# Spill rows for dropped adjacency cells in place of a bounds check, and a later wait for the adjacency scatter in the layer loop

A Trainium2 kernel in raw Bass, reviewed for correctness before it was run.

## The reference

~~~python
import numpy as np
import jax
import jax.numpy as jnp
def _softmax(x, axis=-1):
    return jax.nn.softmax(x, axis=axis)
def _gelu(x):
    return jax.nn.gelu(x, approximate=True)
def _silu(x):
    return jax.nn.silu(x)
def _sigmoid(x):
    return jax.nn.sigmoid(x)
def _layernorm(x, axis=-1, eps=1e-05):
    m = jnp.mean(x, axis=axis, keepdims=True)
    v = jnp.var(x, axis=axis, keepdims=True)
    return (x - m) / jnp.sqrt(v + eps)
def _scatter_add(tgt, idx, src, axis=0):
    return tgt.at[idx].add(src)
def _segment_sum(src, seg, n):
    return jax.ops.segment_sum(src, seg, n)
kernel_name = 'mk_gnn_preln_d4_gnn_r8_87a4b0'
def setup_inputs(seed: int=0):
    np.random.seed(seed)
    _w = jnp.asarray
    def _rec_inputs():
        import jax
        import jax.numpy as jnp
        _gk = jax.random.key(seed)
        x = -0.000202 + 1 * jax.random.normal(jax.random.fold_in(_gk, 1), (12500, 64), jnp.float32)
        _s = jax.random.randint(jax.random.fold_in(_gk, 2), (100000,), 0, 12500, jnp.int32)
        _d = jax.random.randint(jax.random.fold_in(_gk, 3), (100000,), 0, 12500, jnp.int32)
        _loop = jnp.arange(12500, dtype=jnp.int32)
        src = jnp.concatenate([_s, _d, _loop])
        dst = jnp.concatenate([_d, _s, _loop])
        _o = jnp.argsort(dst, stable=True)
        src = src[_o]
        dst = dst[_o]
        edge_attr_32 = -5.16925e-05 + 1.00005 * jax.random.normal(jax.random.fold_in(_gk, 12), (212500, 32), jnp.float32)
        edge_weight = jax.random.uniform(jax.random.fold_in(_gk, 14), (212500,), jnp.float32, 0.0, 0.999999)
        node_vec1 = 0.0014194 + 1.00024 * jax.random.normal(jax.random.fold_in(_gk, 15), (12500, 1), jnp.float32)
        return (x, src, dst, edge_attr_32, edge_weight, node_vec1)
    x, src, dst, edge_attr_32, edge_weight, node_vec1 = _rec_inputs()
    def _L0_gnn_setup():
        import jax, jax.numpy as jnp
        import numpy as np
        N_NODES = 12500
        N_EDGES = 200000
        IN_CH = 64
        OUT_CH = 64
        key = jax.random.key(seed)
        ks = jax.random.split(key, 8)
        x = jax.random.normal(ks[0], (N_NODES, IN_CH), dtype=jnp.float32)
        edge_index = jax.random.randint(ks[1], (2, N_EDGES), 0, N_NODES, dtype=jnp.int64)
        edge_weight = jax.random.uniform(ks[2], (N_EDGES,), dtype=jnp.float32)
        s1 = 1.0 / np.sqrt(IN_CH)
        s2 = 1.0 / np.sqrt(2 * IN_CH)
        pool_w = jax.random.uniform(ks[3], (IN_CH, IN_CH), minval=-s1, maxval=s1, dtype=jnp.float32)
        pool_b = jax.random.uniform(ks[4], (IN_CH,), minval=-s1, maxval=s1, dtype=jnp.float32)
        final_w = jax.random.uniform(ks[5], (OUT_CH, 2 * IN_CH), minval=-s2, maxval=s2, dtype=jnp.float32)
        final_b = jax.random.uniform(ks[6], (OUT_CH,), minval=-s2, maxval=s2, dtype=jnp.float32)
        coef = jnp.float32(0.5)
        return {'x': x, 'edge_index': edge_index, 'edge_weight': edge_weight, 'pool_w': pool_w, 'pool_b': pool_b, 'final_w': final_w, 'final_b': final_b, 'coef': coef}
    _L0_gnn_all = _L0_gnn_setup()
    _L0_gnn_in = {k: v for k, v in _L0_gnn_all.items() if k in ('pool_w', 'pool_b', 'final_w', 'final_b', 'coef')}
    del _L0_gnn_all
    def _L1_gnn_setup():
        import jax, jax.numpy as jnp
        import numpy as np
        N = 12500
        E = 200000
        D = 64
        L = 4
        EPS = 1e-05
        key = jax.random.key(seed)
        k = jax.random.split(key, 4)
        x = jax.random.normal(k[0], (N, D), dtype=jnp.float32)
        edge_index = jax.random.randint(k[1], (2, E), 0, N, dtype=jnp.int32)
        Ws = jax.random.normal(k[2], (L, D, D), dtype=jnp.float32) * (1.0 / np.sqrt(D))
        bs = jnp.zeros((L, D), dtype=jnp.float32)
        ln_w = jnp.ones((L, D), dtype=jnp.float32)
        ln_b = jnp.zeros((L, D), dtype=jnp.float32)
        return {'x': x, 'edge_index': edge_index, 'Ws': Ws, 'bs': bs, 'ln_w': ln_w, 'ln_b': ln_b}
    _L1_gnn_all = _L1_gnn_setup()
    _L1_gnn_in = {k: v for k, v in _L1_gnn_all.items() if k in ('Ws', 'bs', 'ln_w', 'ln_b')}
    del _L1_gnn_all
    def _L2_gnn_setup():
        import jax, jax.numpy as jnp
        import numpy as np
        N = 6250
        E = 200000
        IN_DIM = 64
        OUT_DIM = 64
        key = jax.random.key(seed)
        ks = jax.random.split(key, 8)
        mu = jax.random.normal(ks[0], (N, IN_DIM), dtype=jnp.float32)
        x = jax.random.normal(ks[1], (N, 1), dtype=jnp.float32)
        edge_index = jax.random.randint(ks[2], (2, E), 0, N, dtype=jnp.int64)
        edge_w = jax.random.uniform(ks[3], (E,), dtype=jnp.float32)
        W1 = jax.random.normal(ks[4], (OUT_DIM, 1), dtype=jnp.float32) * (1.0 / 1.0)
        W2 = jax.random.normal(ks[5], (OUT_DIM, 1), dtype=jnp.float32) * (1.0 / 1.0)
        W3 = jax.random.normal(ks[6], (OUT_DIM, IN_DIM), dtype=jnp.float32) * (1.0 / np.sqrt(IN_DIM))
        W4 = jax.random.normal(ks[7], (OUT_DIM, 3 * OUT_DIM), dtype=jnp.float32) * (1.0 / np.sqrt(3 * OUT_DIM))
        return {'mu': mu, 'x': x, 'edge_index': edge_index, 'edge_w': edge_w, 'W1': W1, 'W2': W2, 'W3': W3, 'W4': W4}
    _L2_gnn_all = _L2_gnn_setup()
    _L2_gnn_in = {k: v for k, v in _L2_gnn_all.items() if k in ('W1', 'W2', 'W3', 'W4')}
    del _L2_gnn_all
    def _L3_gnn_setup():
        import jax, jax.numpy as jnp
        import numpy as np
        N_NODES = 12500
        N_EDGES = 400000
        EDGE_OUT = 32
        HID = 128
        NODE_OUT = 64
        N_GRAPHS = 16
        key = jax.random.key(seed)
        ks = jax.random.split(key, 9)
        x = jax.random.normal(ks[0], (N_NODES, 64), dtype=jnp.float32)
        edge_index = jax.random.randint(ks[1], (2, N_EDGES), 0, N_NODES, dtype=jnp.int64)
        edge_attr = jax.random.normal(ks[2], (N_EDGES, EDGE_OUT), dtype=jnp.float32)
        u = jax.random.normal(ks[3], (N_GRAPHS, 1), dtype=jnp.float32)
        batch = jnp.sort(jax.random.randint(ks[4], (N_NODES,), 0, N_GRAPHS, dtype=jnp.int64))
        d_in = 3 * EDGE_OUT + 1
        W1 = jax.random.normal(ks[5], (d_in, HID), dtype=jnp.float32) / np.sqrt(d_in)
        b1 = jnp.zeros((HID,), dtype=jnp.float32)
        W2 = jax.random.normal(ks[6], (HID, NODE_OUT), dtype=jnp.float32) / np.sqrt(HID)
        b2 = jnp.zeros((NODE_OUT,), dtype=jnp.float32)
        return {'x': x, 'edge_index': edge_index, 'edge_attr': edge_attr, 'u': u, 'batch': batch, 'W1': W1, 'b1': b1, 'W2': W2, 'b2': b2}
    _L3_gnn_all = _L3_gnn_setup()
    _L3_gnn_in = {k: v for k, v in _L3_gnn_all.items() if k in ('u', 'W1', 'b1', 'W2', 'b2')}
    del _L3_gnn_all
    return {'x': x, 'src': src, 'dst': dst, 'edge_attr_32': edge_attr_32, 'edge_weight': edge_weight, 'node_vec1': node_vec1, 'L0_gnn_pool_w': _L0_gnn_in['pool_w'], 'L0_gnn_pool_b': _L0_gnn_in['pool_b'], 'L0_gnn_final_w': _L0_gnn_in['final_w'], 'L0_gnn_final_b': _L0_gnn_in['final_b'], 'L0_gnn_coef': _L0_gnn_in['coef'], 'L1_gnn_Ws': _L1_gnn_in['Ws'], 'L1_gnn_bs': _L1_gnn_in['bs'], 'L1_gnn_ln_w': _L1_gnn_in['ln_w'], 'L1_gnn_ln_b': _L1_gnn_in['ln_b'], 'L2_gnn_W1': _L2_gnn_in['W1'], 'L2_gnn_W2': _L2_gnn_in['W2'], 'L2_gnn_W3': _L2_gnn_in['W3'], 'L2_gnn_W4': _L2_gnn_in['W4'], 'L3_gnn_u': _L3_gnn_in['u'], 'L3_gnn_W1': _L3_gnn_in['W1'], 'L3_gnn_b1': _L3_gnn_in['b1'], 'L3_gnn_W2': _L3_gnn_in['W2'], 'L3_gnn_b2': _L3_gnn_in['b2']}
def reference(x, src, dst, edge_attr_32, edge_weight, node_vec1, L0_gnn_pool_w, L0_gnn_pool_b, L0_gnn_final_w, L0_gnn_final_b, L0_gnn_coef, L1_gnn_Ws, L1_gnn_bs, L1_gnn_ln_w, L1_gnn_ln_b, L2_gnn_W1, L2_gnn_W2, L2_gnn_W3, L2_gnn_W4, L3_gnn_u, L3_gnn_W1, L3_gnn_b1, L3_gnn_W2, L3_gnn_b2):
    import jax
    import jax.numpy as jnp
    def _L0_gnn_ref(x, edge_index, edge_weight, pool_w, pool_b, final_w, final_b, coef):
        import jax, jax.numpy as jnp
        import numpy as np
        N_NODES = 12500
        N_EDGES = 200000
        IN_CH = 64
        OUT_CH = 64
        src, dst = (edge_index[0], edge_index[1])
        all_src = jnp.concatenate([src, dst], axis=0)
        all_dst = jnp.concatenate([dst, src], axis=0)
        mask = all_src != all_dst
        neighbors = jnp.concatenate([x[src], x[dst]], axis=0)
        ew = jnp.concatenate([edge_weight, edge_weight], axis=0)
        edge_features = neighbors * (1.0 + coef * ew[:, None])
        pooled = jax.nn.relu(edge_features @ pool_w.T + pool_b)
        pooled = jnp.where(mask[:, None], pooled, -jnp.inf)
        agg = jax.ops.segment_max(pooled, all_dst, num_segments=x.shape[0])
        agg = jnp.maximum(agg, 0.0)
        h = jnp.concatenate([x, agg], axis=-1)
        return jax.nn.relu(h @ final_w.T + final_b)
    def _L1_gnn_ref(x, edge_index, Ws, bs, ln_w, ln_b):
        import jax, jax.numpy as jnp
        import numpy as np
        N = 12500
        E = 200000
        D = 64
        L = 4
        EPS = 1e-05
        src, dst = (edge_index[0], edge_index[1])
        n = x.shape[0]
        deg = jnp.zeros((n,), x.dtype).at[dst].add(1.0) + 1.0
        dinv = jax.lax.rsqrt(deg)
        enorm = (dinv[src] * dinv[dst])[:, None]
        self_norm = (dinv * dinv)[:, None]
        h = x
        for l in range(Ws.shape[0]):
            hw = h @ Ws[l]
            agg = jnp.zeros_like(hw).at[dst].add(enorm * hw[src])
            agg = agg + self_norm * hw + bs[l]
            mean = jnp.mean(agg)
            var = jnp.mean(jnp.square(agg - mean))
            hn = ln_w[l] * (agg - mean) * jax.lax.rsqrt(var + EPS) + ln_b[l]
            h = jax.nn.relu(hn)
        return h
    def _L2_gnn_ref(mu, x, edge_index, edge_w, W1, W2, W3, W4):
        import jax, jax.numpy as jnp
        import numpy as np
        N = 6250
        E = 200000
        IN_DIM = 64
        OUT_DIM = 64
        relu = jax.nn.relu
        n_nodes = mu.shape[0]
        h_x = relu(x @ W1.T)
        h_e = relu(edge_w[:, None] @ W2.T)
        h_mu = relu(mu @ W3.T)
        dst = edge_index[1]
        src = edge_index[0]
        cat_feat = jnp.concatenate([h_x[dst], h_e, h_mu[dst]], axis=1)
        agg = jax.ops.segment_sum(cat_feat, src, num_segments=n_nodes)
        agg = relu(agg @ W4.T)
        return relu(h_x + h_mu + agg)
    def _L3_gnn_ref(x, edge_index, edge_attr, u, batch, W1, b1, W2, b2):
        import jax, jax.numpy as jnp
        import numpy as np
        N_NODES = 12500
        N_EDGES = 400000
        EDGE_OUT = 32
        HID = 128
        NODE_OUT = 64
        N_GRAPHS = 16
        N = x.shape[0]
        row = edge_index[0]
        seg_sum = jax.ops.segment_sum(edge_attr, row, num_segments=N)
        seg_max = jax.ops.segment_max(edge_attr, row, num_segments=N)
        cnt = jax.ops.segment_sum(jnp.ones((edge_attr.shape[0], 1), edge_attr.dtype), row, num_segments=N)
        seg_mean = seg_sum / jnp.maximum(cnt, 1.0)
        seg_max = jnp.where(cnt > 0, seg_max, 0.0)
        h = jnp.concatenate([seg_sum, seg_max, seg_mean, u[batch]], axis=1)
        h = jax.nn.relu(h @ W1 + b1)
        return h @ W2 + b2
    edge_index = jnp.stack([src, dst])
    batch0 = jnp.zeros((12500,), jnp.int32)
    h = jnp.maximum(_layernorm(x, axis=-1), 0.0)
    x = x + _L0_gnn_ref(h, edge_index, edge_weight, L0_gnn_pool_w, L0_gnn_pool_b, L0_gnn_final_w, L0_gnn_final_b, L0_gnn_coef)
    h = jnp.maximum(_layernorm(x, axis=-1), 0.0)
    x = x + _L1_gnn_ref(h, edge_index, L1_gnn_Ws, L1_gnn_bs, L1_gnn_ln_w, L1_gnn_ln_b)
    h = jnp.maximum(_layernorm(x, axis=-1), 0.0)
    x = x + _L2_gnn_ref(h, node_vec1, edge_index, edge_weight, L2_gnn_W1, L2_gnn_W2, L2_gnn_W3, L2_gnn_W4)
    h = jnp.maximum(_layernorm(x, axis=-1), 0.0)
    x = x + _L3_gnn_ref(h, edge_index, edge_attr_32, L3_gnn_u, batch0, L3_gnn_W1, L3_gnn_b1, L3_gnn_W2, L3_gnn_b2)
    return x
_drawn_inputs = setup_inputs
def setup_inputs(seed=0):
    import zlib
    import numpy as np
    out = dict(_drawn_inputs(seed))
    spreads = {'L1_gnn_bs': (0.0, 0.1),
     'L1_gnn_ln_w': (1.0, 0.2),
     'L1_gnn_ln_b': (0.0, 0.1),
     'L3_gnn_b1': (0.0, 0.746),
     'L3_gnn_b2': (0.0, 0.542)}
    factors = {'L0_gnn_pool_b': 5.498, 'L0_gnn_final_b': 2.762, 'L3_gnn_u': 7.386}
    for name, (base, spread) in spreads.items():
        noise = np.random.default_rng([zlib.crc32(name.encode()), seed]).standard_normal(out[name].shape)
        drawn = base * np.exp(spread * noise) if base else spread * noise
        out[name] = jnp.asarray(drawn.astype(out[name].dtype))
    for name, factor in factors.items():
        out[name] = (out[name] * factor).astype(out[name].dtype)
    return out
~~~

## The kernel before

This version passed the check below.

Parts that the change does not touch are left out, as marked.

~~~python
import concourse.bass as bass
from concourse import mybir
from contextlib import ExitStack
F32 = mybir.dt.float32
BF16 = mybir.dt.bfloat16
U8 = mybir.dt.uint8
U16 = mybir.dt.uint16
I32 = mybir.dt.int32
ALU = mybir.AluOpType
ACT = mybir.ActivationFunctionType
AX = mybir.AxisListType
D = 64
AD = 32
P = 128
GT = 7
KC = 4
CE = KC * P
RW = D + AD + 4
C_WP, C_WN, C_DST, C_SRC = 96, 97, 98, 99
D0 = RW - D
A0 = D - AD - 4
NS = AD + 4
EW = NS + AD
BIG = 3.4028234e38
SELF = 1e33
EPS = 1e-5
LAYERS = 4
FULL = 256
NV = 7
NR = 5
def sizes(n_nodes, n_edges):
    nj = -(-n_nodes // (P * GT * 2)) * GT * 2
    tiles = -(-n_edges // (P * KC * 8)) * KC * 8
    return nj, tiles
def positive(value):
    return not isinstance(value, int) or value > 0
def gnn_kernel(nc, n_nodes, n_edges, a, out):
    NJ, TILES = sizes(n_nodes, n_edges)
    NP = NJ * P
    EP = TILES * P
    H = EP // 2
    NCH = TILES // (2 * KC)
    NIT = NCH // 4
    NG = NJ // GT
    GW = GT * D
    assert NP > n_nodes or EP == n_edges
    assert NJ <= P and NIT > NG + 1 and LAYERS * NIT == NCH
    AB = NJ + NV
    CELLS = AB * P * NP
    NOWHERE = AB * P
    NK = AB // NR
    TW = TILES // 8
    VW = -(-TILES // NV)
    assert AB % NR == 0 and AB > 2 * NIT and VW < FULL and NJ % (2 * GT) == 0 and TILES % 8 == 0 and NJ * NOWHERE < 1 << 24
    def dram(name, shape, dt):
        return nc.dram_tensor(name, shape, dt, kind="Internal").ap()
    table = dram("node_table", (NP, D), F32)
    fill = dram("fill_rows", (H, 2 * D), F32)
    rec = dram("records", (EP, RW), F32)
    runs = dram("runs", (H, 2 * D), F32)
    runs_l0 = dram("runs_l0", (H, 2 * D), F32)
    runs_e = dram("runs_e", (H, 2 * EW), F32)
    same_dst = dram("same_dst", (2, H), BF16)
    same_src = dram("same_src", (2, H), BF16)
    adj = dram("adj", (AB * P, NP), U8)
    dinv_n = dram("dinv_n", (1, NP), F32)
    ctx = ExitStack()
    with ctx:
        def sb(name, shape, dt=F32):
            return ctx.enter_context(nc.sbuf_tensor(name, shape, dt))
        sems = {}
        def sem(name):
            if name not in sems:
                sems[name] = ctx.enter_context(nc.semaphore(name))
            return sems[name]
        X = sb("X", [P, NJ * D])
        Hn = sb("Hn", [P, NJ * D])
        T = sb("T", [P, NJ * D])
        AGB = sb("AG", [P, max(NJ * D, 3 * TILES + 16)])
        AG = AGB[:, 0:NJ * D]
        EA = sb("EA", [P, max(4 * TILES, NJ * EW)])
        def v3(t, j0=0, n=NJ):
            return t[:, j0 * D:(j0 + n) * D].rearrange("p (j d) -> p j d", d=D)
        def group(t, g):
            return t[:, bass.ds(g * GW, GW)].rearrange("p (j d) -> p j d", d=D)
        s_q = EA[:, 0:TILES]
        pen_q = EA[:, TILES:2 * TILES]
        w_q = EA[:, 2 * TILES:3 * TILES]
        srcf_q = EA[:, 3 * TILES:4 * TILES]
        KEYS = AGB[:, 0:2 * (TILES + KC)].bitcast(BF16).rearrange("p (i t) -> p i t", i=4)
        dstf_q = AGB[:, 2 * (TILES + KC):2 * (TILES + KC) + TILES]
        SI = srcf_q.bitcast(I32)
        DI = pen_q.bitcast(I32)
        tmp_i = dstf_q.bitcast(I32)
        G = sb("G", [P, 4, KC * P])
        M = sb("M", [P, 2, 2 * CE], BF16)
        L = sb("L", [P, 2, CE])
        S = sb("S", [P, 2, CE])
        R = sb("R", [P, 4, CE])
        RT = sb("RT", [P, 4, 8, RW])
        RTf = RT[:, :, :, :].rearrange("p s q r -> p (s q r)")
        Gs = RTf[:, 0:2 * CE].rearrange("p (s e) -> p s e", s=2)
        IDX = sb("IDX", [P, 4, 8], I32)
        OH = sb("OH", [P, 2, 4, KC, P], BF16)
# ... lines 105 to 107 left out
        SAME = Lf[:, 0:CE].bitcast(BF16).rearrange("p (x k e) -> p x k e", x=2, k=KC)
# ... lines 109 to 111 left out
        DX = Gf[:, 0:TILES + 1].bitcast(I32)
        MD = Rf[:, 0:TILES // 2].bitcast(BF16)
        assert TILES < 4 * CE
        lku = sb("lku", [P, 2, KC])
        ends_e = EA[:, 0:NJ * EW].rearrange("p (j d) -> p j d", d=EW)
# ... lines 117 to 121 left out
        E_WIN = [rtf(CE), Gf[:, 0:CE]]
        E_PEN = [rtf(CE), Gf[:, CE:2 * CE]]
        E_SUM = [rtf(CE), Gf[:, 2 * CE:3 * CE]]
        E_MAX = [rtf(CE), Gf[:, 3 * CE:4 * CE]]
        E_MASK = [rtf(CE // 2).bitcast(BF16), Rf[:, 0:CE // 2].bitcast(BF16)]
        E_OUT = [rtf(2 * KC * EW), Rf[:, CE // 2:CE // 2 + 2 * KC * EW]]
        assert rt_off[0] <= 4 * 8 * RW
        PAIRS = AGB[:, 0:2 * TILES].rearrange("p (t x) -> p t x", x=2)
        MS = AGB[:, 2 * TILES:2 * TILES + TILES // 2 + 1].bitcast(BF16)
        ME = AGB[:, 2 * TILES + TILES // 2 + 1:3 * TILES + 2].bitcast(BF16)
        RN, DN, W1, W2 = (EA[:, i * TILES:(i + 1) * TILES] for i in range(4))
        CELL = DN.bitcast(I32)
        OHf = OH[:, :, :, :, :].rearrange("p a b k e -> p (a b k e)").bitcast(F32)
        VAL = OHf[:, 0:TILES // 4].bitcast(U8)
        PN = sb("PN", [P, 2, 2])
        c2 = sb("c2", [P, 4])
        CS = sb("CS", [1, P + 1])
        srow = sb("srow", [P, NV], I32)
        row_f = sb("row_f", [P, NV])
        vrow = sb("vrow", [P, NV])
        Z = sb("Z", [P, 2, GT * P])
        Zf = Z[:, :, :].rearrange("p a b -> p (a b)")
        junk_look = Z[:, :, :].rearrange("p a b -> p (a b)")[:, 0:8 * P].rearrange("p (x k e) -> p x k e", x=2, k=KC)
        ZTs = Gf[:, 0:GT * P]
        ZP = [Gf[:, i * GT * P:(i + 1) * GT * P] for i in range(2)]
        Z3Ts, HS = ZP
        t1, t2, t3 = Lf[:, 0:GT * NS], Lf[:, GT * NS:2 * GT * NS], Lf[:, 2 * GT * NS:GT * EW + GT * NS]
        QW = GT * P
        FM = Hn[:, :]
        TERMS = [T[:, 0:NJ * D // 2].bitcast(BF16), T[:, NJ * D // 2:NJ * D].bitcast(BF16), RTf[:, 0:NJ * D // 2].bitcast(BF16)]
        RAW = [AGB[:, i * QW // 2:(i + 1) * QW // 2].bitcast(U8) for i in range(NR)]
        RING = [AGB[:, NR * QW // 2 + i * QW:NR * QW // 2 + (i + 1) * QW].bitcast(BF16) for i in range(NR - 1)]
        RING.append(M[:, :, :].rearrange("p s e -> p (s e)")[:, 0:2 * QW])
        BY_ACT = [i for i in range(NR) if i % 2 == 0]
        BY_DVE = [i for i in range(NR) if i % 2 == 1]
        NA, ND = len(BY_ACT), len(BY_DVE)
        MLP_AT = 8, 15
        DINVB = [Zf[:, i * QW:(i + 1) * QW] for i in range(2)]
        TT = [Gf[:, 0:QW], Gf[:, QW:2 * QW], Rf[:, 0:QW]]
        REST = [Lf[:, 0:QW], S[:, :, :].rearrange("p s e -> p (s e)")[:, 0:QW]]
        ZL = [Rf[:, QW:2 * QW], OHf[:, 2 * CE:2 * CE + QW]]
        VT = AGB[:, NR * QW // 2 + (NR - 1) * QW:NR * QW // 2 + (NR - 1) * QW + NV * D]
        UE = LAYERS * NJ // (2 * GT)
        FIN = [TT[2], REST[1]]
        Z3S = OHf[:, 0:GT * (3 * AD + 1)]
        RAWP = [AGB[:, i * QW:(i + 1) * QW].bitcast(U16) for i in range(3)]
        RINGE = [AGB[:, (3 + i) * QW:(4 + i) * QW].bitcast(BF16) for i in range(NR - 1)]
        RINGE.append(RING[NR - 1])
        srel = sb("srel", [P, NV])
        TILE = [(0, K) for K in range(NJ)] + [(g + 1, K) for g in range(NJ // (2 * GT)) for K in range(NJ + NV)]
        FIRST = {t: n for n, t in enumerate(TILE)}
        ON_ACT = [K < NJ and n % 8 in (0, 2, 3, 5, 7) for n, (_, K) in enumerate(TILE)]
        RE = UE * AB
        A_AT = [NA * (RE // NR + 1) + sum(ON_ACT[:n + 1]) for n in range(len(TILE))]
        D_AT = [ND * (RE // NR + 1) + n + 1 - sum(ON_ACT[:n + 1]) for n in range(len(TILE))]
        PAIR = [(g, m) for g in range(NJ // (2 * GT) + 1) for m in range(NJ // 2)]
        assert RE % NR == 0 and NP % (2 * P) == 0
        def pair_tiles(b):
            g, m = PAIR[b]
# ... lines 181 to 187 left out
        BN = sb("BN", [P, 2 * NG // 2, 6])
# ... lines 189 to 191 left out
        CARG = L[:, 0, 0:GW]
        LW = L[:, 1, 0:GW]
        CR = sb("CR", [P, D])
        CR2 = sb("CR2", [P, D])
        CRE = sb("CRE", [P, EW])
# ... lines 197 to 218 left out
        iota_b = sb("iota_b", [P, P], BF16)
        pidx = sb("pidx", [P, 1])
        ident = sb("ident", [P, P])
        ident_b = sb("ident_b", [P, P], BF16)
# ... lines 223 to 225 left out
        HC = sb("HC", [P, 5, P])
        VR = HC[:, :, :].rearrange("p a b -> p (a b)")[:, 0:NV * D]
# ... lines 228 to 247 left out
        PS = ctx.enter_context(nc.psum_tensor("PS", [P, 8 * 512], F32))
# ... lines 249 to 262 left out
        DVE_AT = ("w_zero", "consts", "w12_ready", "md_ready", "zeroed", "row_sums", "starts_in", "rows_ready", "ms_ready",
                  "run_sums", "run_carry", "cells_ready")
        PE_AT = ("row_offs", "starts_t", "run_sums_t", "run_carry_t")
# ... lines 266 to 270 left out
        W = {"params": 0}
        N1, N2, N3, N4 = 0, NCH, 2 * NCH, 3 * NCH
        QB, QE = 0, NG
        NG2, GW2 = NG // 2, 2 * GW
        UA, UD = 0, NG2
        TP = NG2 * 16
        SPLIT = [(0, 512), (512, QW - 512)]
        PER_SLOT = [len(range(s, NG2, 3)) for s in range(3)]
        assert NP - n_nodes < QW - 512
        ZEROS = 16 * AB
        adj_cells = adj.rearrange("r (c o) -> (r c) o", o=1)
        adj_pairs = adj.bitcast(U16)
        table_n = table.rearrange("(j p) d -> p j d", p=P)
        def blocks(t):
            return t.rearrange("p (j d) -> p j d", d=D)
        assert 2 * CE <= 2 * GT * P
        @block.sync
        def _(sp):
# ... lines 289 to 379 left out
            sp.wait_ge(sem("dh_in"), 16)
            node_h = sp.value_load(dh[0:1, 0:1], min_val=0, max_val=NP - 1)
            sp.wait_ge(sem("filled"), 16 * NJ)
            sp.dma_start(fill64[1:2, :], table[bass.ds(node_h, 1), :]).then_inc(sem("fill_b"), 16)
# ... lines 384 to 427 left out
                    step3(it, i, False)
            def carry_in(dst, src, n):
                sp.dma_start(dst, src).then_inc(sem("carry"), 16)
            for i in range(4):
                sp.wait_ge(sem(f"runs_out{i}"), 16 * NIT * 2)
            carry_in(CR[:, :], dbc(runs_l0[H - 1:H, 0:D], P), 0)
            carry_in(CR2[:, :], dbc(runs[H - 1:H, 0:D], P), 0)
            sp.wait_ge(sem("zo_used"), QB + NG)
            attr_in(0, 0)
            attr_in(1, 1)
            def attr_step(d, x):
                attr_in(d + 2, x)
                attr_out(d, x)
            attr_step(0, 0)
            attr_step(1, 1)
            for u in range(1, NCH // 2 - 1):
                for x in range(2):
                    attr_step(u * 2 + x, x)
            for x in range(2):
                attr_out(NCH - 2 + x, x)
            for x in range(2):
                sp.wait_ge(sem(f"e_out{x}"), 8 * NCH)
            sp.wait_ge(sem("h_ready"), 1)
            sp.wait_ge(sem("adj_full"), 16 * TILES)
            sp.wait_ge(sem("dinv_out"), 16)
            def adj_in(u, g, r, i):
                if i in BY_ACT:
                    sp.wait_ge(sem("conv_a"), u * (NA * NK) + (r * NA + (i // 2 + 1)))
                else:
                    sp.wait_ge(sem("conv_d"), u * (ND * NK) + (r * ND + (i // 2 + 1)))
                sp.dma_start(RAW[i], adj[bass.ds(r * (NR * P) + i * P, P), bass.ds(g * (2 * QW), 2 * QW)])\
                  .then_inc(sem(f"ring_in{i}"), 16)
            def group_end(u, g, x):
                sp.wait_ge(sem("group_used"), u + 1)
                for h in range(2):
                    sp.dma_start(DINVB[x][h * D:(h + 1) * D, :],
                                 dinv_n[:, bass.ds(g * (2 * QW) + h * QW, QW)].broadcast_to([D, QW])).then_inc(sem(f"dinvb_in{x}"), 16)
            with sp.Fori(0, LAYERS) as l:
                for i in range(NR):
                    adj_in(l * NG2, 0, 0, i)
                for s in range(NG2):
                    sp.wait_ge(sem("tt_ready"), l * NG2 + s + 1)
                    sp.sem_inc(sem("turns"), 1)
                    sp.dma_start(table_n[:, s * 2 * GT:(s + 1) * 2 * GT, :], blocks(TT[s % 3])).then_inc(sem(f"layer_table{s % 3}"), 16)
                with sp.Fori(1, NK) as r:
                    for i in range(NR):
                        adj_in(l * NG2, 0, r, i)
                group_end(l * NG2, 0, 0)
                with sp.Fori(0, NG2 // 2) as v:
                    for x in range(2):
                        g = v * 2 + x + 1
                        with sp.Fori(0, NK) as r:
                            for i in range(NR):
                                adj_in(l * NG2 + g, g, r, i)
                        group_end(l * NG2 + g, g, (x + 1) % 2)
            sp.dma_start(CRE[:, :], dbc(runs_e[H - 1:H, 0:EW], P)).then_inc(sem("carry_e"), 16)
            table_out(1)
            sp.wait_ge(sem("table_out"), TP + 16)
            sp.dma_start(AG.rearrange("p (m y) -> p m y", y=2 * D), table.rearrange("(m p e) d -> p m (e d)", p=P, e=2)).then_inc(sem("pair_table"), 16)
            def out_rows(g):
                sp.wait_ge(sem("x_ready"), g + 1)
                sp.dma_start(out[:, g * GW2:(g + 1) * GW2], X[:, g * GW2:(g + 1) * GW2]).then_inc(sem("out"), 16)
            sp.wait_ge(sem("table_out"), TP + 16)
            sp.wait_ge(sem("terms"), UE + NG2)
            for b, (g, m) in enumerate(PAIR):
                if b >= 3:
                    for n in pair_tiles(b - 3):
                        if ON_ACT[n]:
                            sp.wait_ge(sem("conv_a"), A_AT[n])
                        else:
                            sp.wait_ge(sem("conv_d"), D_AT[n])
                rows = adj_pairs[NP:NP + NV * P, m * P:(m + 1) * P] if g == 0 else adj_pairs[(g - 1) * 2 * QW:g * 2 * QW, m * P:(m + 1) * P]
                sp.dma_start_transpose(RAWP[b % 3][:, 0:rows.shape[0]].unsqueeze(1), rows).then_inc(sem(f"ring_in{b % 3}"), 16)
                if m == NJ // 2 - 1 and g >= 2:
# ... lines 502 to 505 left out
        def _(pool):
# ... lines 507 to 509 left out
            def gather_pass(used, n0, loads, per, tables):
# ... lines 511 to 523 left out
                for i in range(4):
                    step(0, i)
                with pool.Fori(1, NIT) as it:
                    for i in range(4):
                        step(it, i)
# ... lines 529 to 531 left out
            for j in range(NJ):
                pool.indirect_dma_start(
                    fill64, bass.IndirectOffsetOnAxis(ap=begrow[:, j:j + 1], axis=0),
                    T[:, j * D:(j + 1) * D], None, bounds_check=EP - 1, oob_is_err=False).then_inc(sem("filled"), 16)
            def scatter(it, i):
                pool.wait_ge(sem(f"attr_in{i}"), it * 32 + 32)
# ... lines 538 to 544 left out
                for q in range(8):
                    pool.indirect_dma_start(
                        rec, bass.IndirectOffsetOnAxis(ap=IDX[:, i, q:q + 1], axis=0),
                        RT[:, i, q, :], None).then_inc(sem(f"scattered{i}"), 16)
            with pool.Fori(0, NIT) as it:
                for i in range(4):
                    scatter(it, i)
            def ends(dst, rows, idx, n):
                for g in range(NG):
                    s = g % 2
                    done = (n + g) // 2 * 16 * GT
                    if positive(done):
                        pool.wait_ge(sem(f"ends{s}"), done)
                    pool.sem_inc(sem("turns"), 1)
                    for k in range(GT):
                        j = g * GT + k
                        pool.indirect_dma_start(dst[:, j * D:(j + 1) * D], None, rows,
                                                bass.IndirectOffsetOnAxis(ap=idx[:, j:j + 1], axis=0)).then_inc(sem(f"ends{s}"), 16)
            def runs_done(n):
                for i in range(4):
                    pool.wait_ge(sem(f"runs_out{i}"), 16 * NIT * n)
                    pool.sem_inc(sem("turns"), 1)
            runs_done(1)
            for i in range(4):
                pool.wait_ge(sem(f"scattered{i}"), NIT * 128)
                pool.sem_inc(sem("turns"), 1)
            ends(T, runs_l064, endrow[0], 0)
            def adj_out(t0, t1):
                for t in range(t0, t1):
                    pool.indirect_dma_start(
                        adj_cells, bass.IndirectOffsetOnAxis(ap=CELL[:, t:t + 1], axis=0),
                        VAL[:, t:t + 1], None, bounds_check=CELLS - 1, oob_is_err=False).then_inc(sem("adj_full"), 16)
            pool.wait_ge(sem("adj_zero"), ZEROS)
            pool.wait_ge(*dve_at("cells_ready"))
            adj_out(0, TILES // 4)
            runs_done(2)
            ends(AG, runs64, endrow[1], NG)
            adj_out(TILES // 4, TILES)
            pool.wait_ge(sem("adj_full"), 16 * TILES)
            for x in range(2):
                pool.wait_ge(sem(f"e_out{x}"), 8 * NCH)
            for g in range(NG):
                s = g % 2
                if g >= 2:
                    pool.wait_ge(sem(f"ends_e{s}"), g // 2 * 16 * GT)
                pool.sem_inc(sem("turns"), 1)
                for k in range(GT):
                    j = g * GT + k
                    pool.indirect_dma_start(EA[:, j * EW:(j + 1) * EW], None, runs_e_rows,
                                            bass.IndirectOffsetOnAxis(ap=endrow[1][:, j:j + 1], axis=0)).then_inc(sem(f"ends_e{s}"), 16)
            with pool.Fori(0, LAYERS) as l:
                for s in range(3):
                    pool.wait_ge(sem(f"layer_table{s}"), l * (16 * PER_SLOT[s]) + 16 * PER_SLOT[s])
                    pool.sem_inc(sem("turns"), 1)
                for k in range(NV):
# ... lines 600 to 602 left out
        def _(pe):
# ... lines 604 to 728 left out
            HB = 2 * NCH
# ... lines 730 to 801 left out
            for m in range(2):
                t = pe.transpose(bank(6)[0:1, m * P:(m + 1) * P], c2[:, m:m + 1], ident[:, :])
            t.then_inc(sem("pe_at"), 1)
            pe.wait_ge(*dve_at("run_carry"))
# ... lines 806 to 865 left out
            def dense(u, x, first, l):
                base = 2 * x * 512
                pe.wait_ge(sem("group_used"), u + 1)
                for K in range(AB):
                    i, r = K % NR, K // NR
                    if i in BY_ACT:
                        pe.wait_ge(sem("conv_a"), u * (NA * NK) + (r * NA + NA + i // 2 + 1))
                    else:
                        pe.wait_ge(sem("conv_d"), u * (ND * NK) + (r * ND + ND + i // 2 + 1))
                    if K < NJ:
                        products(lambda t: TERMS[t][:, K * D:(K + 1) * D], RING[i], base, x, K == 0, False).then_inc(sem("ring_free"), 1)
# ... lines 877 to 880 left out
            def own(g, x):
# ... lines 882 to 888 left out
                m.then_inc(sem("group_done"), 1)
            with pe.Fori(0, LAYERS) as l:
                for g in range(NG2):
                    pe.wait_ge(sem("zl_ready"), l * NG2 + (NG2 + g + 1))
# ... lines 893 to 973 left out
        def _(act):
# ... lines 975 to 1025 left out
            fv = fill.rearrange("(p r) d -> p (r d)", p=P)
            zero_half = zero_rows[:, 0:NP // 8].bitcast(U8).unsqueeze(1).broadcast_to([P, 2, NP // 2])
            def adj_zero(row):
                act.dma_start(adj[bass.ds(row, P), :].rearrange("p (a e) -> p a e", a=2), zero_half).then_inc(sem("adj_zero"), 16)
            for k in range(2 * NIT, AB):
                adj_zero(k * P)
            def zeroes(c):
# ... lines 1033 to 1162 left out
                             cols(FM, g).rearrange("p (h b d) -> p b h d", h=2, b=GT)).then_inc(sem("zl_ready"), 1)
                if g >= 1:
                    o = (4 + 2 * ((g - 1) % 2)) * 512
                    act.wait_ge(sem("fm_t"), g)
                    act.copy(cols(FM, g - 1), PS[:, o:o + QW]).then_inc(sem("fm_ready"), 1)
            def hidden(g, n, used):
                if used is not None:
                    act.wait_ge(*used)
                act.activation(ZL[g % 2], cols(FM, g), ACT.Relu, scale=pcols[:, 0:1], bias=pcols[:, 1:2]).then_inc(sem("zl_ready"), 1)
            act.wait_ge(sem("fm_ready"), NG2)
            for i in BY_ACT:
                act.sem_inc(sem("conv_a"), 1)
            def to_bf16(u, r):
                for i in BY_ACT:
                    act.wait_ge(sem(f"ring_in{i}"), u * (16 * NK) + (r * 16 + 16))
                    act.wait_ge(sem("ring_free"), u * AB + (r * NR + (i + 1)))
                    act.copy(RING[i], RAW[i]).then_inc(sem("conv_a"), 1)
            def virtual_terms(l):
                act.wait_ge(sem("vt_in"), l * (16 * NV) + 16 * NV)
                act.activation(VT3[:, 0, :], VT[:, :], ACT.Copy, scale=float(FULL)).then_inc(sem("vt_hi"), 1)
                act.wait_ge(sem("vt_rest"), l + 1)
                act.copy(VT3[:, 1, :], VR[:, :]).then_inc(sem("vt_mid"), 1)
            with act.Fori(0, LAYERS) as l:
                to_bf16(l * NG2, 0)
                act.wait_ge(sem("pcols_ready"), l + 1)
                act.sem_inc(sem("turns"), 1)
                for g in range(NG2 + 2):
                    if g < NG2:
                        hidden(g, None, (sem("proj"), l * NG2 + g - 1) if g >= 2 else None)
                    if 1 <= g <= NG2:
                        act.wait_ge(sem("tt_ready"), l * NG2 + g)
                        act.copy(cols(TERMS[0], g - 1), TT[(g - 1) % 3]).then_inc(sem("hi"), 1)
                    if g >= 2:
                        act.wait_ge(sem("rest"), l * NG2 + g - 1)
                        act.copy(cols(TERMS[1], g - 2), REST[g % 2]).then_inc(sem("mid"), 1)
                with act.Fori(1, NK // 2) as r:
                    to_bf16(l * NG2, r)
                virtual_terms(l)
                with act.Fori(NK // 2, NK) as r:
                    to_bf16(l * NG2, r)
                with act.Fori(1, NG2) as g:
                    with act.Fori(0, NK) as r:
                        to_bf16(l * NG2 + g, r)
                act.wait_ge(sem("var_ready"), l + 1)
                act.activation(mv[:, 5:6], mv[:, 4:5], ACT.Sqrt).then_inc(sem("std_ready"), 1)
            act.wait_ge(sem("pcols_ready"), LAYERS + 1)
            act.sem_inc(sem("turns"), 1)
            for g in range(NG2):
                hidden(g, None, (sem("xl"), g - 1) if g >= 2 else None)
            root(4)
            pairs_in(UD)
            project(D + 2, QE)
            K3 = 3 * AD + 1
            def mlp(g, i):
                if i == 0:
                    act.wait_ge(sem("z3t"), g + 1)
                    act.copy(Z3Ts[0:K3, :], PS[0:K3, 4 * 512:4 * 512 + GT * P]).then_inc(sem("z3ts_ready"), 1)
                if i == 1:
                    act.wait_ge(sem("h3"), g + 1)
# ... lines 1222 to 1241 left out
            def virtual_split():
                act.wait_ge(sem("vt_t"), 1)
                for lo, hi, h in ((0, 4, 0), (4, NV, 1)):
                    t = act.activation(blocks(VT3[:, 0, :])[:, lo:hi, :], v_of(lo, hi, h), ACT.Copy, scale=float(FULL))
                t.then_inc(sem("vt_hi"), 1)
                act.wait_ge(sem("vt_rest"), LAYERS + 1)
                act.copy(VT3[:, 1, :], VR[:, :]).then_inc(sem("vt_mid"), 1)
            for n, (g, K) in enumerate(TILE):
                if ON_ACT[n]:
                    b = pair_of(n)
                    act.wait_ge(sem(f"ring_in{b % 3}"), 16 * (RE // NR + b // 3 + 1))
                    act.wait_ge(sem("ring_free"), RE + n + 1)
                    raw = RAWP[b % 3].bitcast(U8).rearrange("p (s e) -> p s e", e=2)
                    w = NV * P if g == 0 else 2 * QW
                    act.copy(RINGE[n % NR][:, 0:w], raw[:, 0:w, K % 2]).then_inc(sem("conv_a"), 1)
# ... lines 1257 to 1271 left out
        def _(dve):
# ... lines 1273 to 1295 left out
            then(dve.tensor_copy(iota_b[:, :], iota_f[:, :]))
            then(dve.tensor_copy(pidx[:, :], pidx_i[:, :]))
            then(dve.tensor_copy(nb[:, :], na[:, :].bitcast(I32)))
            dve.tensor_scalar(ident[:, :], iota_f[:, :], pidx[:, 0:1], None, ALU.is_equal)
            dve.tensor_scalar(ident_b[:, :], iota_f[:, :], pidx[:, 0:1], None, ALU.is_equal)
            dve.tensor_scalar(below[:, :], iota_f[:, :], pidx[:, 0:1], None, ALU.is_gt)
            dve.memset(ones[:, :], 1.0)
            then(dve.memset(HC[:, :, :], 0.0))
# ... lines 1304 to 1440 left out
            def row_of(dst, e, w):
                then(dve.tensor_scalar(w, e, float(H), float(-(2 * H - 1)), ALU.is_ge, ALU.mult))
                then(dve.scalar_tensor_tensor(w, e, 2.0, w, ALU.mult, ALU.add))
                return w
            for i in range(2):
                then(dve.tensor_scalar(has[i][:, :], cnt[i][:, :], 1.0, None, ALU.min))
                then(dve.tensor_tensor(na[:, :], beg[i][:, :], cnt[i][:, :], ALU.add))
                then(dve.tensor_scalar(nb[:, :], na[:, :], float(H), None, ALU.is_gt))
                then(dve.scalar_tensor_tensor(span[i][:, :], beg[i][:, :], float(H), nb[:, :], ALU.is_lt, ALU.mult))
                then(dve.tensor_scalar(na[:, :], na[:, :], -1.0, 0.0, ALU.add, ALU.max))
                row_of(None, na[:, :], nb[:, :])
                then(dve.tensor_copy(endrow[i][:, :], nb[:, :]))
            row_of(None, beg[0][:, :], nb[:, :])
            then(dve.tensor_scalar(na[:, :], has[0][:, :], float(-(1 << 22)), float(1 << 22), ALU.mult, ALU.add))
            then(dve.tensor_tensor(nb[:, :], nb[:, :], na[:, :], ALU.add))
            then(dve.tensor_copy(begrow[:, :], nb[:, :]))
# ... lines 1457 to 1540 left out
                then(dve.tensor_tensor(m[:, TILES:TILES + 1], PN[:, 1:2, k], PAIRS[:, TILES - 1:TILES, k], ALU.is_equal))
                if k == 1:
                    dve.sem_inc(sem("dve_at"), 1)
            then(dve.tensor_tensor(ME[:, 0:TILES + 1], ME[:, 0:TILES + 1], MS[:, 0:TILES + 1], ALU.mult))
            again, goes_on = ME[:, 0:TILES], ME[:, 1:TILES + 1]
            every = ones[:, 0:1].broadcast_to([P, TILES])
            then(dve.tensor_tensor_scan(RN, again, every, 0.0, ALU.mult, ALU.add))
            dve.tensor_copy(c2[:, 0:1], RN[:, TILES - 1:TILES])
            then(dve.tensor_reduce(c2[:, 1:2], again, AX.X, ALU.min))
            dve.sem_inc(sem("dve_at"), 1)
            dve.wait_ge(*pe_at("run_sums_t"))
            then(dve.tensor_copy(CARG[0:1, 0:P], bank(6)[0:1, 0:P]))
            then(dve.tensor_tensor_scan(CS[0:1, 1:P + 1], bank(6)[0:1, P:2 * P], CARG[0:1, 0:P], 0.0, ALU.mult, ALU.add))
            dve.sem_inc(sem("dve_at"), 1)
            dve.wait_ge(*pe_at("run_carry_t"))
            then(dve.tensor_copy(c2[:, 2:3], bank(7)[:, 0:1]))
            then(dve.tensor_tensor_scan(RN, again, every, c2[:, 2:3], ALU.mult, ALU.add))
            W1i, W2i = W1.bitcast(I32), W2.bitcast(I32)
            then(dve.tensor_copy(W1i, RN))
            then(dve.tensor_scalar(W1i, W1i, FULL - 1, None, ALU.bitwise_and))
            then(dve.tensor_scalar(RN, W1i, 0.0, None, ALU.is_equal))
            then(dve.tensor_tensor(VAL, W1i, RN, ALU.add))
            for k in range(NV):
                t = dve.tensor_scalar(vrow[:, k:k + 1], pidx[:, 0:1], float(NP + k * P), None, ALU.add)
            then(t)
            def part(k):
                return slice(k * VW, min((k + 1) * VW, TILES))
            def cell_of(cells, rows, own_row, own_col):
                then(dve.tensor_tensor(W1, RN, own_row, ALU.mult))
                for k in range(NV):
                    t = dve.tensor_reduce(row_f[:, k:k + 1], W1[:, part(k)], AX.X, ALU.max)
                then(t)
                then(dve.tensor_copy(rows[:, :], row_f[:, :]))
                then(dve.tensor_scalar(W1, goes_on, float(NOWHERE), None, ALU.mult))
                then(dve.tensor_tensor(W1, W1, own_row, ALU.max))
                for k in range(NV):
                    t = dve.tensor_scalar(W2[:, part(k)], W1[:, part(k)], -1.0, vrow[:, k:k + 1], ALU.mult, ALU.add)
                then(t)
                then(dve.tensor_tensor(W2, RN, W2, ALU.mult))
                then(dve.tensor_tensor(W2, W2, W1, ALU.add))
                then(dve.tensor_copy(cells, own_col))
                then(dve.tensor_scalar(W1i, cells, 7, None, ALU.logical_shift_right))
                then(dve.scalar_tensor_tensor(W2i, W2, float(NJ), W1i, ALU.mult, ALU.add))
                dve.tensor_scalar(cells, cells, P - 1, None, ALU.bitwise_and)
                then(dve.tensor_scalar(W2i, W2i, 7, None, ALU.logical_shift_left))
                then(dve.tensor_tensor(cells, W2i, cells, ALU.bitwise_or))
                dve.sem_inc(sem("dve_at"), 1)
            cell_of(CELL, srow, own_s, own_d)
            def step3(it, i, first):
                c = it * 4 + i
                s = i % 2
                dve.wait_ge(sem("l3r"), c + 1)
                masks_there(it, i, 2 * NIT)
                dve.wait_ge(sem("back"), c + N3 - NCH - 1)
                dve.wait_ge(sem("scanned"), c + N3)
                scan(i, c + N3, L[:, s, :], ALU.mult, ALU.max, first and i == 0).then_inc(sem("scanned"), 1)
            for i in range(4):
# ... lines 1598 to 1645 left out
            for x in range(2):
                dve.wait_ge(sem(f"e_out{x}"), 8 * NCH)
            then(dve.memset(ncol[:, :], float(NJ * D)))
            then(dve.memset(ncol[D:P, :], float(NJ * D - (NP - n_nodes))))
            dve.sem_inc(sem("pcols_ready"), 1)
            dve.sem_inc(sem("group_used"), 1)
# ... lines 1652 to 1656 left out
            for i in BY_DVE:
                dve.sem_inc(sem("conv_d"), 1)
            def to_bf16(u, r):
                for i in BY_DVE:
                    dve.wait_ge(sem(f"ring_in{i}"), u * (16 * NK) + (r * 16 + 16))
                    dve.wait_ge(sem("ring_free"), u * AB + (r * NR + (i + 1)))
                    dve.tensor_copy(RING[i], RAW[i]).then_inc(sem("conv_d"), 1)
            def virtual_terms(l):
                dve.wait_ge(sem("vt_hi"), l + 1)
                dve.scalar_tensor_tensor(VR[:, :], VT[:, :], float(FULL), VT3[:, 0, :], ALU.mult, ALU.subtract).then_inc(sem("vt_rest"), 1)
                dve.wait_ge(sem("vt_mid"), l + 1)
                dve.tensor_tensor(VT3[:, 2, :], VR[:, :], VT3[:, 1, :], ALU.subtract).then_inc(sem("virt_ready"), 1)
            with dve.Fori(0, LAYERS) as l:
                for g in range(NG2 + 2):
                    if g < NG2:
# ... lines 1672 to 1684 left out
                    if g >= 2:
                        dve.wait_ge(sem("mid"), l * NG2 + g - 1)
                        dve.tensor_tensor(cols(TERMS[2], g - 2), REST[g % 2], cols(TERMS[1], g - 2), ALU.subtract).then_inc(sem("terms"), 1)
                with dve.Fori(0, NK // 2) as r:
                    to_bf16(l * NG2, r)
                virtual_terms(l)
                with dve.Fori(NK // 2, NK) as r:
                    to_bf16(l * NG2, r)
                def scaled(g):
                    x = g % 2
# ... lines 1695 to 1700 left out
                    for k, (c, w) in enumerate(SPLIT):
                        f = cols(FM, g)[:, c:c + w]
                        if g == NG2 - 1 and k == 1:
                            dve.bn_stats(BN[0:D, 2 * g + k, :], f[0:D, :])
                            t = dve.bn_stats(BN[D:P, 2 * g + k, :], f[D:P, 0:w - (NP - n_nodes)])
                        else:
                            t = dve.bn_stats(BN[:, 2 * g + k, :], f)
                    return t
                for g in range(1, NG2):
                    to_bf16(l * NG2 + g, 0)
                    scaled(g - 1)
                    with dve.Fori(1, NK) as r:
                        to_bf16(l * NG2 + g, r)
                t = scaled(NG2 - 1)
                step = Steps("layer_order", l * 12)
# ... lines 1716 to 1735 left out
                dve.sem_inc(sem("pcols_ready"), 1)
                assert step.k == 12
            for g in range(NG2):
                o = (4 + 2 * (g % 2)) * 512
# ... lines 1740 to 1758 left out
            for j in range(2 * GT):
                t = dve.tensor_scalar(Zf[:, j * P:(j + 1) * P], iota_f[:, :], float(j * P), None, ALU.add)
            then(t)
            dve.memset(ZL[0], 0.0).then_inc(sem("zl_clear"), 1)
# ... lines 1763 to 1820 left out
            def virtual_split():
                dve.wait_ge(sem("vt_hi"), LAYERS + 1)
                for lo, hi, h in ((0, 4, 0), (4, NV, 1)):
                    t = dve.scalar_tensor_tensor(blocks(VR)[:, lo:hi, :], v_of(lo, hi, h), float(FULL), blocks(VT3[:, 0, :])[:, lo:hi, :],
                                                 ALU.mult, ALU.subtract)
                t.then_inc(sem("vt_rest"), 1)
                dve.wait_ge(sem("vt_mid"), LAYERS + 1)
                dve.tensor_tensor(VT3[:, 2, :], VR[:, :], VT3[:, 1, :], ALU.subtract).then_inc(sem("virt_ready"), 1)
            for n, (g, K) in enumerate(TILE):
                if K == NJ:
                    then(dve.tensor_scalar(srel[:, :], row_f[:, :], float((1 - g) * 2 * QW), None, ALU.add))
                if not ON_ACT[n]:
                    if K < NJ:
                        b = pair_of(n)
                        dve.wait_ge(sem(f"ring_in{b % 3}"), 16 * (RE // NR + b // 3 + 1))
                        dve.wait_ge(sem("ring_free"), RE + n + 1)
                        raw = RAWP[b % 3].bitcast(U8).rearrange("p (s e) -> p s e", e=2)
                        w = NV * P if g == 0 else 2 * QW
                        dve.tensor_copy(RINGE[n % NR][:, 0:w], raw[:, 0:w, K % 2]).then_inc(sem("conv_d"), 1)
# ... lines 1840 to 1855 left out
def kernel(**inputs):
    import numpy as np
    import concourse.bacc as bacc
    from concourse.bass_utils import run_bass_kernel_spmd as run
    i = {k: np.asarray(v) for k, v in inputs.items()}
    n, e = i["x"].shape[0], i["src"].shape[0]
    NJ, TILES = sizes(n, e)
    NP, EP = NJ * P, TILES * P
# ... lines 1864 to 1867 left out
    def chunked(x):
        return np.ascontiguousarray(x.reshape(2, TILES // (2 * KC), KC, P).transpose(3, 1, 2, 0).reshape(P, TILES))
    src, dst = pad(i["src"], EP, NP - 1), pad(i["dst"], EP, NP - 1)
    w4_t = i["L2_gnn_W4"].T
    arrays = {
        "x": by_block(pad(i["x"], NP)), "src_q": chunked(src), "dst_q": chunked(dst),
        "dst_ext": np.concatenate([np.full(1, -1, dst.dtype), dst])[None],
        "ew_q": chunked(pad(i["edge_weight"], EP)), "attr": pad(i["edge_attr_32"], EP),
        "v": by_block(pad(i["node_vec1"], NP)), "poolw_t": i["L0_gnn_pool_w"].T, "pool_b": i["L0_gnn_pool_b"][:, None],
        "finalw_t": i["L0_gnn_final_w"].T, "final_b": i["L0_gnn_final_b"][None],
        "coef": i["L0_gnn_coef"].reshape(1, 1), "ws": i["L1_gnn_Ws"].reshape(-1, D),
# ... lines 1879 to 1885 left out
    aps = {k: nc.dram_tensor(f"in_{k}", v.shape, mybir.dt.from_np(v.dtype), kind="ExternalInput").ap()
           for k, v in arrays.items()}
    out = nc.dram_tensor("out_x", (P, NJ * D), F32, kind="ExternalOutput").ap()
    gnn_kernel(nc, n, e, aps, out)
    r = run(nc, [{f"in_{k}": v for k, v in arrays.items()}], core_ids=[0])
    return r.results[0]["out_x"].reshape(P, NJ, D).transpose(1, 0, 2).reshape(NP, D)[:n]
~~~

## The change

Edge copies that are neither the last of their (src, dst) run nor a 256th copy should leave the adjacency matrix untouched. The change adds 128 spill rows to `adj`, gives each partition its own row through `c2[:, 3:4]`, and drops the bounds check from the scatter. It also moves the `adj_full` wait, the first adjacency loads and ScalarE's first conversions behind the layer's table stores, so that the first layer's projection overlaps the end of the scatter.

~~~diff
--- before.py
+++ after.py
@@ -45,14 +45,14 @@
     GW = GT * D
     assert NP > n_nodes or EP == n_edges
     assert NJ <= P and NIT > NG + 1 and LAYERS * NIT == NCH
     AB = NJ + NV
-    CELLS = AB * P * NP
     NOWHERE = AB * P
+    AR = AB * P + P
     NK = AB // NR
     TW = TILES // 8
     VW = -(-TILES // NV)
-    assert AB % NR == 0 and AB > 2 * NIT and VW < FULL and NJ % (2 * GT) == 0 and TILES % 8 == 0 and NJ * NOWHERE < 1 << 24
+    assert AB % NR == 0 and AB > 2 * NIT and VW < FULL and NJ % (2 * GT) == 0 and TILES % 8 == 0 and NJ * AR < 1 << 24
     def dram(name, shape, dt):
         return nc.dram_tensor(name, shape, dt, kind="Internal").ap()
     table = dram("node_table", (NP, D), F32)
     fill = dram("fill_rows", (H, 2 * D), F32)
@@ -61,9 +61,9 @@
     runs_l0 = dram("runs_l0", (H, 2 * D), F32)
     runs_e = dram("runs_e", (H, 2 * EW), F32)
     same_dst = dram("same_dst", (2, H), BF16)
     same_src = dram("same_src", (2, H), BF16)
-    adj = dram("adj", (AB * P, NP), U8)
+    adj = dram("adj", (AR, NP), U8)
     dinv_n = dram("dinv_n", (1, NP), F32)
     ctx = ExitStack()
     with ctx:
         def sb(name, shape, dt=F32):
@@ -447,9 +447,8 @@
                 attr_out(NCH - 2 + x, x)
             for x in range(2):
                 sp.wait_ge(sem(f"e_out{x}"), 8 * NCH)
             sp.wait_ge(sem("h_ready"), 1)
-            sp.wait_ge(sem("adj_full"), 16 * TILES)
             sp.wait_ge(sem("dinv_out"), 16)
             def adj_in(u, g, r, i):
                 if i in BY_ACT:
                     sp.wait_ge(sem("conv_a"), u * (NA * NK) + (r * NA + (i // 2 + 1)))
@@ -462,14 +461,15 @@
                 for h in range(2):
                     sp.dma_start(DINVB[x][h * D:(h + 1) * D, :],
                                  dinv_n[:, bass.ds(g * (2 * QW) + h * QW, QW)].broadcast_to([D, QW])).then_inc(sem(f"dinvb_in{x}"), 16)
             with sp.Fori(0, LAYERS) as l:
-                for i in range(NR):
-                    adj_in(l * NG2, 0, 0, i)
                 for s in range(NG2):
                     sp.wait_ge(sem("tt_ready"), l * NG2 + s + 1)
                     sp.sem_inc(sem("turns"), 1)
                     sp.dma_start(table_n[:, s * 2 * GT:(s + 1) * 2 * GT, :], blocks(TT[s % 3])).then_inc(sem(f"layer_table{s % 3}"), 16)
+                sp.wait_ge(sem("adj_full"), 16 * TILES)
+                for i in range(NR):
+                    adj_in(l * NG2, 0, 0, i)
                 with sp.Fori(1, NK) as r:
                     for i in range(NR):
                         adj_in(l * NG2, 0, r, i)
                 group_end(l * NG2, 0, 0)
@@ -572,9 +572,9 @@
             def adj_out(t0, t1):
                 for t in range(t0, t1):
                     pool.indirect_dma_start(
                         adj_cells, bass.IndirectOffsetOnAxis(ap=CELL[:, t:t + 1], axis=0),
-                        VAL[:, t:t + 1], None, bounds_check=CELLS - 1, oob_is_err=False).then_inc(sem("adj_full"), 16)
+                        VAL[:, t:t + 1], None).then_inc(sem("adj_full"), 16)
             pool.wait_ge(sem("adj_zero"), ZEROS)
             pool.wait_ge(*dve_at("cells_ready"))
             adj_out(0, TILES // 4)
             runs_done(2)
@@ -1182,9 +1182,8 @@
                 act.activation(VT3[:, 0, :], VT[:, :], ACT.Copy, scale=float(FULL)).then_inc(sem("vt_hi"), 1)
                 act.wait_ge(sem("vt_rest"), l + 1)
                 act.copy(VT3[:, 1, :], VR[:, :]).then_inc(sem("vt_mid"), 1)
             with act.Fori(0, LAYERS) as l:
-                to_bf16(l * NG2, 0)
                 act.wait_ge(sem("pcols_ready"), l + 1)
                 act.sem_inc(sem("turns"), 1)
                 for g in range(NG2 + 2):
                     if g < NG2:
@@ -1194,9 +1193,9 @@
                         act.copy(cols(TERMS[0], g - 1), TT[(g - 1) % 3]).then_inc(sem("hi"), 1)
                     if g >= 2:
                         act.wait_ge(sem("rest"), l * NG2 + g - 1)
                         act.copy(cols(TERMS[1], g - 2), REST[g % 2]).then_inc(sem("mid"), 1)
-                with act.Fori(1, NK // 2) as r:
+                with act.Fori(0, NK // 2) as r:
                     to_bf16(l * NG2, r)
                 virtual_terms(l)
                 with act.Fori(NK // 2, NK) as r:
                     to_bf16(l * NG2, r)
@@ -1560,19 +1559,19 @@
             then(dve.tensor_scalar(W1i, W1i, FULL - 1, None, ALU.bitwise_and))
             then(dve.tensor_scalar(RN, W1i, 0.0, None, ALU.is_equal))
             then(dve.tensor_tensor(VAL, W1i, RN, ALU.add))
             for k in range(NV):
-                t = dve.tensor_scalar(vrow[:, k:k + 1], pidx[:, 0:1], float(NP + k * P), None, ALU.add)
-            then(t)
+                dve.tensor_scalar(vrow[:, k:k + 1], pidx[:, 0:1], float(NP + k * P), None, ALU.add)
+            then(dve.tensor_scalar(c2[:, 3:4], pidx[:, 0:1], float(NOWHERE), None, ALU.add))
             def part(k):
                 return slice(k * VW, min((k + 1) * VW, TILES))
             def cell_of(cells, rows, own_row, own_col):
                 then(dve.tensor_tensor(W1, RN, own_row, ALU.mult))
                 for k in range(NV):
                     t = dve.tensor_reduce(row_f[:, k:k + 1], W1[:, part(k)], AX.X, ALU.max)
                 then(t)
                 then(dve.tensor_copy(rows[:, :], row_f[:, :]))
-                then(dve.tensor_scalar(W1, goes_on, float(NOWHERE), None, ALU.mult))
+                then(dve.tensor_scalar(W1, goes_on, c2[:, 3:4], None, ALU.mult))
                 then(dve.tensor_tensor(W1, W1, own_row, ALU.max))
                 for k in range(NV):
                     t = dve.tensor_scalar(W2[:, part(k)], W1[:, part(k)], -1.0, vrow[:, k:k + 1], ALU.mult, ALU.add)
                 then(t)
~~~

## The check

The check is the build for the chip, then a run in the instruction-level simulator with its race detector on. The run must end, and the outputs must be finite and agree with the reference within bounds. The ways it can end:

A. it passes
B. a data race: two accesses to the same memory (SBUF, PSUM or DRAM) that nothing orders, a PSUM bank conflict among them
C. a semaphore race: a wait that different increments can meet, or an increment or clear that is not ordered with a wait and can change what the wait sees
D. deadlock or hang: instructions wait on each other for ever, whether the build finds the cycle, the simulator stops, or the run times out
E. NaN or inf turns up in an output or on the way
F. wrong values: finite, but they differ from the reference by more than the check allows
G. a read of memory that was never written or still holds another tile's data, or an access out of bounds
H. the build refuses the kernel: no space, an operand or instruction that the hardware rules do not allow, or a check of the builder such as low-precision accumulation
I. the chip stops the program with an error

## The review, before the run

**Sizes.** NJ = 98, NP = 12544, TILES = 1664, EP = 212992, AB = 105, NK = 21, NG2 = 7. NOWHERE = 13440 and AR = 13568. The new assert holds: 98 × 13568 = 1,329,664 < 2^24.

**Cell arithmetic.** A copy that goes on gets row 13440 + p, and `max` with `own_row` (at most 12543) keeps it. The 256th copy of a run is replaced by `vrow`, at most 13439. The largest cell is 13567 × 12544 + 12543, about 170.2 million. That lies inside `adj_cells` and int32, so no index needs the removed check.

**`c2[:, 3:4]`.** The visible code uses columns 0 to 2 only. `then(...)` on the new instruction also covers the `vrow` writes before it, as the old `then(t)` covered the earlier ones of its loop. The operand is an ordinary [P, 1] fp32 scalar.

**Spill rows unread.** `adj_in` stops at row AB*P, and the transposes read rows up to NP + NV*P, which is the same bound. Not zeroing the spill rows is harmless.

**Moved wait, deadlock.** SP now needs `tt_ready` seven times before `adj_full`. Those come from DVE after PE's projections, which need ScalarE's `hidden`. ScalarE no longer waits for `ring_in` first, so the chain is looser than before. VectorE already converted r = 0 after its term work.

**Counts.** ScalarE runs r = 0..9, then `virtual_terms`, then r = 10..20, so `conv_a` and `ring_in` totals are unchanged. `adj_full` ends at exactly 26624, and waiting for it again in each layer is harmless.

**Earlier layer work against the scatter in flight.** The scatter reads `CELL` in EA and `VAL` in `OHf[0:416]`. Early writes go to ZL[1] at `OHf[1024:1920]`, ZL[0] in R, TERMS in T and RT, TT in G and R, and REST in L and S. None overlaps. Pool refills EA only after its own `adj_full` wait. RAW, which overlaps AG, is loaded later than before and still after `h_ready`. The early table stores follow `runs_out`, `e_out` and `tt_ready`.

**Scatter destinations: the least trusted place.** `adj_out` issues 1664 indirect DMAs in two calls, with no wait in its loop:

`VAL[:, t:t + 1], None).then_inc(sem("adj_full"), 16)`

Before, every write that landed had its own byte: the last copy of a pair has a unique (row, column), each 256th copy has its own virtual row per part and partition, and all others were dropped by the bounds check.

Now the others land at (13440 + p, own column). The row separates partitions within one DMA. It does not separate two values of t in one partition with the same column.

That case is certain. Padding adds 212992 − 212500 = 492 edges, all (12543, 12543). The run scan and the `VW < FULL` argument imply consecutive edges along each partition, so they occupy partition 127, t = 1172..1663. The last copy goes to its own cell and the 256th to a virtual row. The other 490 go to byte 13567 × 12544 + 12543, from 490 DMAs and with different run counts. A random self-edge adds smaller collisions: both directions plus the loop make three equal pairs, so two spill writes.

The Trainium skill's DMA page ("DMA: Bandwidth & Descriptors") says that sharing an engine or queue does not order two DMAs; only a completion wait does. `adj_full` is waited on only after all of them. The bytes are never read, so the values stay right, but these are unordered write-write pairs in DRAM. The earlier version cannot settle how the detector treats them, because all its scatter destinations were distinct. The change passes only if the detector does not follow indirect destinations or takes the queue as ordered.

**Numerics** are otherwise unchanged.

A 0.39, B 0.52, C 0.02, D 0.02, E 0.005, F 0.015, G 0.02, H 0.005, I 0.005

Forecast: B

## The result

The version failed with a data race.

~~~text
RaceCondition: Single-core race (core 0)
WRITE(adj) without proper synchronization with prior op WRITE(adj) that updates adj_full to 5104, but this WRITE only waited on adj_full >= 3616. Both are SDMA packets (numbered per (queue, engine) ring, over the whole run, in the order their producers registered them): prior is packet #3842 on SWDGE queue 0 (qPoolDynamic) engine 10; current is packet #3843 on SWDGE queue 0 (qPoolDynamic) engine 10: same ring (engine 10), but no packet from #3842 up to (not including) #3843 carries DMB or WB, and a bit on the later packet itself orders nothing before it. Remedy: DMB or WB on the earlier packet [cut]
Prior Instruction I-8542 :  PL DMACopy out=[dt.uint8@adj_set:[[1, 170196992], [1, 1]]] in=[dt.uint8@OH_set+318:[[8192, 128], [1, 1]], dt.int32@EA_set+1982:[[6664, 128], [1, 1]], R[Pool_last_index_8540]] queue=qPoolDynamic mode=Copy oob_is_err=True cce_op=AluOpType.bypass single_packet=False ant_dge_precooked=False  update:S[adj_full]+=16
Current Instruction I-8545 :  PL DMACopy out=[dt.uint8@adj_set:[[1, 170196992], [1, 1]]] in=[dt.uint8@OH_set+319:[[8192, 128], [1, 1]], dt.int32@EA_set+1983:[[6664, 128], [1, 1]], R[Pool_last_index_8543]] queue=qPoolDynamic mode=Copy oob_is_err=True cce_op=AluOpType.bypass single_packet=False ant_dge_precooked=False  update:S[adj_full]+=16
~~~

## The repair

A later version passed the same check. Against the failing version:

~~~diff
--- before.py
+++ after.py
@@ -1571,19 +1571,25 @@
                 then(t)
                 then(dve.tensor_copy(rows[:, :], row_f[:, :]))
                 then(dve.tensor_scalar(W1, goes_on, c2[:, 3:4], None, ALU.mult))
                 then(dve.tensor_tensor(W1, W1, own_row, ALU.max))
                 for k in range(NV):
                     t = dve.tensor_scalar(W2[:, part(k)], W1[:, part(k)], -1.0, vrow[:, k:k + 1], ALU.mult, ALU.add)
                 then(t)
                 then(dve.tensor_tensor(W2, RN, W2, ALU.mult))
                 then(dve.tensor_tensor(W2, W2, W1, ALU.add))
-                then(dve.tensor_copy(cells, own_col))
+                own = cells.bitcast(F32)
+                then(dve.tensor_tensor_scan(own, every, every, -1.0, ALU.mult, ALU.add))
+                then(dve.tensor_tensor(own, own, own_col, ALU.subtract))
+                then(dve.scalar_tensor_tensor(W1, RN, 0.0, goes_on, ALU.is_equal, ALU.mult))
+                then(dve.tensor_tensor(own, own, W1, ALU.mult))
+                then(dve.tensor_tensor(own, own, own_col, ALU.add))
+                then(dve.tensor_copy(cells, own))
                 then(dve.tensor_scalar(W1i, cells, 7, None, ALU.logical_shift_right))
                 then(dve.scalar_tensor_tensor(W2i, W2, float(NJ), W1i, ALU.mult, ALU.add))
                 dve.tensor_scalar(cells, cells, P - 1, None, ALU.bitwise_and)
                 then(dve.tensor_scalar(W2i, W2i, 7, None, ALU.logical_shift_left))
                 then(dve.tensor_tensor(cells, W2i, cells, ALU.bitwise_or))
                 dve.sem_inc(sem("dve_at"), 1)
             cell_of(CELL, srow, own_s, own_d)
             def step3(it, i, first):
                 c = it * 4 + i
~~~

## Why

**What the change did to dropped copies.** A copy of a (src, dst) pair that goes on, and is not a 256th copy, must leave the adjacency matrix alone. The earlier version gave it row `NOWHERE`, which put its cell past `CELLS - 1`, and `bounds_check=CELLS - 1, oob_is_err=False` dropped the write. The writes that did land all had different bytes.

The new version removes that check and gives dropped copies a real row:

`then(dve.tensor_scalar(W1, goes_on, c2[:, 3:4], None, ALU.mult))`

The row is 13440 + p. The column still comes from `then(dve.tensor_copy(cells, own_col))`. Two dropped copies in one partition with the same column therefore have the same byte. Copies of one pair sit at consecutive t, and each t is its own DMA in `adj_out`, with no wait in its loop.

**The message, counted out.** `adj_full` rises by 16 per DMA, so 5104 is the 319th, t = 318. The operands agree: `OH_set+318` is `VAL` column 318, and `EA_set+1982` is 1664 + 318 in `CELL`. The current instruction has `OH_set+319` and `EA_set+1983`, so t = 319. Both belong to `adj_out(0, TILES // 4)`, which covers t = 0..415.

For these two to share a byte, some partition must hold one pair at t = 318, 319 and 320, so that both 318 and 319 are dropped. A random edge with equal ends makes such a triple: both directions plus the self loop. With 100,000 draws over 12,500 nodes, about eight are expected. The 492 padding edges collide more often, but at t = 1172..1663, in the later call.

The detector puts both packets on the same ring and finds no DMB or WB from the earlier one. The current write had waited only for 3616, the 226th DMA, so nothing ordered t = 318 before t = 319.

**The repair.** The scan with initial value -1 writes `own` = 0, 1, 2, … along t. The mask `(RN, 0.0, goes_on, is_equal, mult)` is 1 exactly for dropped copies, since `RN` is 1 on a 256th copy. Subtracting `own_col`, multiplying by the mask and adding `own_col` back gives column t for a dropped copy and `own_col` for every other. The values are small integers, exact in fp32, and t reaches at most 1663 < 12544.

Each dropped copy now has byte (13440 + p, t), which no other (p, t) shares. This cures the race: no byte is named twice, and no wait or barrier was added between the DMAs of the scatter. `tensor_copy(cells, own)` only returns the column to int32. The moved `adj_full` wait and ScalarE's loop from 0 are still in the passing version and have nothing to do with the fault.

**Not settled.** The message does not print the byte or the partition; the triple is inferred from the code. A coarser conflict is unlikely: after the repair, consecutive dropped copies occupy adjacent bytes of one row, written by consecutive DMAs, and the check passed. Where the `adj_full >= 3616` ordering comes from is not visible in the printed code. Whether the padding collisions would also have been reported is not shown.

## On a chip

The two writes are unordered on the chip as well: the skill's page "DMA: Bandwidth & Descriptors" says that one engine or queue does not order two DMAs, and that the ordering a kernel author has is a wait on the first one's completion semaphore. By the printed code the harm is nil, because `adj_in` and the transposes stop before row 13440 and do not read the spill rows, so it does not matter which write lands last. No chip run is shown.

## The review in hindsight

The review was right. The deciding step was to ask whether the spill destinations are distinct: "The row separates partitions within one DMA. It does not separate two values of t in one partition with the same column." It paired this with the absence of any wait in the loop of `adj_out`. It also compared against the earlier version, in which every landing write had its own byte.

The reported pair was not the one the review put first. It built the case on the 490 padding copies at t = 1172..1663 and called the self-edge triples "smaller collisions". The reported pair is t = 318 and 319, in the first call of `adj_out`, which fits a triple. Both follow from the same lines, so the forecast does not change.

The 0.39 left on a pass rested on whether the detector follows indirect destinations and how it treats one queue. The message answers both for this run: it compared packets of two indirect writes and did not accept the shared ring as order.

## What to carry to other kernels

When a bounds check that drops writes is replaced by a dump area, those writes become real and need destinations of their own or, where they come from different DMAs, an order between them. Work out the dump address as a function of every index that varies within one DMA or between unordered DMAs, the loop counter as well as the partition, and look for inputs with repeated keys, such as padding and self loops. A shared queue or ring does not by itself order two DMA writes, and here the detector reported the pair although nothing visible reads the bytes.
